# Macaron layer: top-two routed experts, block-local attention, routed experts again

A Trainium2 kernel in raw Bass, and a series of changes to it. Each change is traced through the code, then its result is given.

The kernel runs a routed feed-forward layer, attention, and a second routed feed-forward layer over 32 tiles of 128 tokens held in `X`. In the first layer group 0 goes through all eight experts densely, and the other seven groups are sent by `pool` as indirect DMAs into `xs`; in the second layer all eight groups are sent. For each layer `ffn(ph)`, with `results(ph)` on `pool`, runs on five queues at once: `sync` loads slots from `xs`, the tensor engine transposes and multiplies, the scalar and vector engines gate, and `pool` scatters the results to `ys`. PSUM is one tensor `PS` of eight banks whose names (`ROUTER`, `HPS`, `XTP`, `BBANK`, `M0`, `M1`) reuse the same banks in different stages. Everything is ordered by hand with counting semaphores: 16 per DMA, 1 per engine instruction.

## The inputs

The reference program's inputs, by name, type and shape:

~~~text
L0_attn_x: float32 [16, 256, 128]
L0_attn_Wq: float32 [128, 128]
L0_attn_bq: float32 [128]
L0_attn_Wk: float32 [128, 128]
L0_attn_bk: float32 [128]
L0_attn_Wv: float32 [128, 128]
L0_attn_bv: float32 [128]
L0_attn_Wo: float32 [128, 128]
L0_attn_bo: float32 [128]
L0_ffn_router_scale: float32 [128]
L0_ffn_router_w: float32 [128, 8]
L0_ffn_gating_w: float32 [8, 2, 256, 128]
L0_ffn_linear_w: float32 [8, 256, 128]
L0_ffn_per_expert_scale: float32 [8]
~~~

## The kernel

This version passes the check below. Parts that the changes do not touch are left out, as marked.

~~~python
from contextlib import ExitStack
import concourse.bass as bass
from concourse import mybir
F32 = mybir.dt.float32
I32 = mybir.dt.int32
U32 = mybir.dt.uint32
ALU = mybir.AluOpType
ACT = mybir.ActivationFunctionType
AX_X = mybir.AxisListType.X
P = 128
NSEQ, L, D = 16, 256, 128
T = NSEQ * L // P
TG = 4
GROUPS = T // TG
H, DH, W = 16, 8, 64
C = L // W
TS = L // P
ROWS32 = 32
HG = P // ROWS32
HQ = H // HG
KINDS = 4
QRING = 6
KRING = 3
LEAD, TAIL = 8, 7
MASKED = -1e9
E, HID, TOPK = 8, 256, 2
GW = 2 * HID
EW = GW + 2 * D
REGION = NSEQ * L + P
RING = 4
XRING = 2 * RING
SLOTS = -(-((NSEQ * L * TOPK + E * (P - 1)) // P) // XRING) * XRING
SPARE = SLOTS - NSEQ * L * TOPK // P + 1
DENSE = 0
ORDER = (1, 0, 2, 3, 4, 5, 6, 7)
SENT = tuple(g for g in ORDER if g != DENSE)
PHASE_SLOTS = (-(-((len(SENT) * TG * P * TOPK + E * (P - 1)) // P) // XRING) * XRING, SLOTS)
FIRST = (0, PHASE_SLOTS[0])
WRITTEN = (2, 1)
SENDS = (16 * TG * TOPK * len(SENT), 16 * TG * TOPK * (len(SENT) + GROUPS))
ROWS = E * REGION + SPARE * P
FILLERS = E + SPARE
PARTS = 4
DIRECT = 2
BOUNDED = "computed on chip from counts that add up to the tokens"
SCALE = float(DH) ** -0.5
LN_EPS, RMS_EPS = 1e-5, 1e-6
def need(eng, sem, value):
    if not (isinstance(value, int) and value <= 0):
        eng.wait_ge(sem, value)
class Steps:
    def __init__(self, eng, sem):
        self.eng, self.sem, self.base, self.n = eng, sem, 0, 0
# ... lines 54 to 57 left out
    def later(self, ins):
        self.n += 1
        ins.then_inc(self.sem, 1)
    def wait(self):
        self.eng.wait_ge(self.sem, self.base + self.n)
    def enter(self, index, first, per):
        self.outside = self.base + self.n
        self.base, self.n, self.per = self.outside + (index - first) * per, 0, per
    def leave(self, times):
        assert self.n == self.per, f"steps in the body: {self.n}, not {self.per}"
        self.base, self.n = self.outside + times * self.per, 0
def macaron(nc, x, wq, bq, wk, bk, wv, bv, wo, bo, rscale, rw, experts, pes, consts, picks, out):
    xs = nc.dram_tensor("xs_rows", [ROWS, D + 1], F32, kind="Internal").ap()
    ys = nc.dram_tensor("ys_rows", [TOPK * NSEQ * L + FILLERS * P, D], F32, kind="Internal").ap()
# ... lines 72 to 74 left out
    with ExitStack() as ctx:
        def sb(name, shape, dt=F32):
            return ctx.enter_context(nc.sbuf_tensor(name, shape, dt))
        def sem(name):
            return ctx.enter_context(nc.semaphore(name))
        X = sb("X", [P, T, D])
        EXP = sb("EXP", [P, E * EW])
        WQ, WK, WV, WO = [sb(name, [P, D]) for name in ("WQ", "WK", "WV", "WO")]
        BQ, BK = sb("BQ", [P, 1]), sb("BK", [P, 1])
        BQS, TINY = sb("BQS", [P, 1]), sb("TINY", [P, 1])
        BV, BVB, BO = sb("BV", [P, 1]), sb("BVB", [P, P]), sb("BO", [P, D])
        RS, RW, RWS = sb("RS", [P, 1]), sb("RW", [P, E]), sb("RWS", [P, E])
        PES = sb("PES", [P, E])
        CN = sb("CN", [P, consts.shape[1]])
        o = 0
        parts = []
        for n in (P, P, P, HQ, E, E, E * (TG * GROUPS + 1), SLOTS * E, E * E, SLOTS, T, FILLERS):
            parts.append(CN[:, o:o + n])
            o += n
        IDN, BEFORE, ONES, HMASK, IOTA, REG0, KTH, SIOTA, TRI, SROW, TOKEN, FROW = parts
        PICKS = sb("PICKS", [P, picks.shape[1]])
        SEL = PICKS[:, 0:(KINDS + 2) * P].rearrange("p (v k) -> p v k", k=P)
        QS = sb("QS", [P, 2, L])
        QM = sb("QM", [P, QRING, 2, HQ, W])
        K = sb("K", [P, KRING, L])
        VM = sb("VM", [P, KRING, 3, H * ROWS32])
        MB = [sb(f"MB{i}", [P, P]) for i in range(2)]
        PT = [sb(f"PT{i}", [P, HG, KINDS * P]) for i in range(2)]
        MOP = [sb(f"MOP{i}", [P, 3, P]) for i in range(2)]
        PVS, RD, OS = sb("PVS", [P, HG, P]), sb("RD", [P, H]), sb("OS", [P, H, DH])
        CW = sb("CW", [P, T, TOPK])
        NHALF, REPS, EULER = sb("NHALF", [P, T]), sb("REPS", [P, T]), sb("EULER", [P, T])
        FILL = sb("FILL", [P, FILLERS, D + 1])
        ALL, LN, RT = [{m: sb(f"{m}_{which}", [P, n]) for m in ("mean", "var", "vareps", "rstd", "msq", "stok", "shift")}
                       for which, n in (("all", T), ("ln", TG), ("rt", TG))]
        BST, BSTR = sb("BST", [P, T // PARTS, 6]), sb("BSTR", [P, TG, 6])
        MSUM, MDIF, M2S = [sb(name, [P, T // PARTS]) for name in ("MSUM", "MDIF", "M2S")]
        XN = sb("XN", [P, TOPK, GROUPS, TG, D + 1])
        XNT = sb("XNT", [P, TG * P])
        LGS, TOP = sb("LGS", [P, TG, E]), sb("TOP", [P, TG, E])
        TIX = sb("TIX", [P, TG, E], U32)
        OH = sb("OH", [P, TOPK, T, E])
        IND = sb("IND", [P, TG, E])
        DL, EX, WZ = sb("DL", [P, T]), sb("EX", [P, T]), sb("WZ", [P, T])
        OHP, PK = sb("OHP", [P, TOPK, TG, E]), sb("PK", [P, TOPK * T])
        BT = sb("BT", [P, TG + 1, E])
        OHD = sb("OHD", [P, TOPK * T, E])
        IDX = sb("IDX", [P, GROUPS, TOPK, TG], U32)
        YG = sb("YG", [P, TOPK, TG, D])
        CNT, NT, END = sb("CNT", [P, E]), sb("NT", [P, E]), sb("END", [P, E])
        CMP = sb("CMP", [P, E * (TG * GROUPS + 1)])
        SLT = sb("SLT", [P, SLOTS * E])
        EID, ST0 = sb("EID", [P, SLOTS]), sb("ST0", [P, SLOTS])
        ROWI, WOFI, TAILI = sb("ROWI", [P, SLOTS], I32), sb("WOFI", [P, SLOTS], I32), sb("TAILI", [P, E], I32)
        XS = sb("XS", [P, XRING, D + 1])
        XST = [sb(f"XST{i}", [P, P]) for i in range(2)]
        GA = [sb(f"GA{i}", [P, HID]) for i in range(2)]
        AV = [sb(f"AV{i}", [P, HID]) for i in range(2)]
        WG = [sb(f"WG{i}", [P, GW]) for i in range(2)]
        YO = sb("YO", [P, XRING, D])
        DW, DA = sb("DW", [P, TG, E]), sb("DA", [P, TG, E])
        XA = sb("XA", [P, TG, D])
        XAT = sb("XAT", [P, L])
        PS = ctx.enter_context(nc.psum_tensor("PS", [P, 8, 512], F32))
        HPS = [PS[:, i, :] for i in range(2)]
        XTP = [PS[:, 2 + i, 0:P] for i in range(2)]
        YPS = [PS[:, 6 + i, 0:D] for i in range(2)]
        ABANK = [PS[:, i, :] for i in range(2)]
        BBANK = [PS[:, 2 + i, :] for i in range(HG)]
        M0, M1 = PS[:, 6, :], PS[:, 7, :]
        EARLY = PS[:, 4, :]
        ROUTER = [PS[:, 4, :], PS[:, 5, :], PS[:, 6, :]]
        XD = PT[1][:, 2, :]
        DG = [PT[0][:, 2 * i:2 * i + 2, :] for i in range(2)]
        DV = [PT[1][:, 0:2, :], QM[:, 0:2, :, :, :].rearrange("p r h a q -> p r (h a q)")]
        DY = PS[:, 7, :]
        x_loaded = [sem(f"x_loaded{h}") for h in range(PARTS)]
        w_loaded, e_loaded, xs_zeroed = sem("w_loaded"), sem("e_loaded"), sem("xs_zeroed")
        consts_set = sem("consts_set")
        pool_consts = sem("pool_consts")
        dve_step, act_step, pool_step = sem("dve_step"), sem("act_step"), sem("pool_step")
        var_ready, rstd_ready, stok_ready = sem("var_ready"), sem("rstd_ready"), sem("stok_ready")
        diff_ready, exp_ready = sem("diff_ready"), sem("exp_ready")
        xn_ready, rt_done, xnt_ready = sem("xn_ready"), sem("rt_done"), sem("xnt_ready")
        lg_done, ind_ready, px_done = sem("lg_done"), sem("ind_ready"), sem("px_done")
        lg_used, px_used = sem("lg_used"), sem("px_used")
        idx_ready = sem("idx_ready")
        scattered = sem("scattered")
        tails_ready = sem("tails_ready")
        table_ready, tails_zeroed = sem("table_ready"), sem("tails_zeroed")
        xs_in = [sem(f"xs_in{i}") for i in range(XRING)]
        ys_out = [sem(f"ys_out{i}") for i in range(XRING)]
        xt_done, xst_ready, h_done = sem("xt_done"), sem("xst_ready"), sem("h_done")
        gelu_done, av_ready, wg_ready = sem("gelu_done"), sem("av_ready"), sem("wg_ready")
        y_done, yo_ready = sem("y_done"), sem("yo_ready")
        yg_in, yg_used = [[sem(f"{name}{c}") for c in range(TOPK)] for name in ("yg_in", "yg_used")]
        results_in, combined = [sem(f"results_in{g}") for g in range(GROUPS)], sem("combined")
        cw_ready, weighted = sem("cw_ready"), sem("weighted")
        fill_ready, xn2_ready = sem("fill_ready"), sem("xn2_ready")
        lnvar_ready, lnrstd_ready = sem("lnvar_ready"), sem("lnrstd_ready")
        lnshift_ready, bo_ready, bo_added = sem("lnshift_ready"), sem("bo_ready"), sem("bo_added")
        shift_ready = sem("shift_ready")
        bv_spread, bvo_done = sem("bv_spread"), sem("bvo_done")
        xa_ready, vx_done, xat_ready, v_ready = sem("xa_ready"), sem("vx_done"), sem("xat_ready"), sem("v_ready")
        vm_ready, vm_zeroed = [sem(f"vm_ready{i}") for i in range(KRING)], sem("vm_zeroed")
        qk_done, q_ready, k_ready, qm_ready = sem("qk_done"), sem("q_ready"), sem("k_ready"), sem("qm_ready")
        s23_done, r2_done, r3_done = sem("s23_done"), sem("r2_done"), sem("r3_done")
        m23_ready, m01_ready, mt_done, mt_ready = sem("m23_ready"), sem("m01_ready"), sem("mt_done"), sem("mt_ready")
        p01_ready, p23_ready, pv_done, pvs_ready = sem("p01_ready"), sem("p23_ready"), sem("pv_done"), sem("pvs_ready")
        to_done, os_ready, res_done = sem("to_done"), sem("os_ready"), sem("res_done")
        picks_loaded = sem("picks_loaded")
        totals_read = sem("totals_read")
        shifts_ready, dense_exp = sem("shifts_ready"), sem("dense_exp")
        dense_first, dense_second, dense_gelu = sem("dense_first"), sem("dense_second"), sem("dense_gelu")
        dense_gated, dense_down, dense_added = sem("dense_gated"), sem("dense_down"), sem("dense_added")
        stored, groups_sent, tiles_sent = sem("stored"), sem("groups_sent"), sem("tiles_sent")
        WEIGHT_LOADS = 12
        def tiles(g, n=TG):
            return bass.ds(g * TG, n)
        def group(i, ahead):
            g, r = divmod(i + ahead, TG)
            return g if r == 0 and 0 <= g < GROUPS else None
        def part_tiles(h):
            return slice(h * T // PARTS, (h + 1) * T // PARTS)
        def blk(t):
            return 0 <= t < T
        def seq(s):
            return 0 <= s < NSEQ
        def two_halves(bank, v):
            return bank[:, v * P:(v + 1) * P].rearrange("p (a q) -> p a q", q=W)
        def moved(i):
            return [n for n, t in enumerate((i, i - 3, i - 4)) if blk(t)]
        block = ctx.enter_context(nc.Block())
        @block.sync
        def _(sp):
            for h in range(PARTS):
                sp.dma_start(X[:, part_tiles(h), :], x_tiles[:, part_tiles(h), :]).then_inc(x_loaded[h], 16)
            for dst, src in ((CN, consts), (RS, rscale), (RW, rw), (PES, pes), (WQ, wq), (WK, wk), (WV, wv),
                             (BQ, bq), (BK, bk), (BV, bv), (BO, bo)):
                sp.dma_start(dst[:, :], src).then_inc(w_loaded, 16)
            sp.dma_start(WO[:, :], wo).then_inc(w_loaded, 16)
            sp.dma_start(PICKS[:, :], picks).then_inc(picks_loaded, 16)
            sp.dma_start(EXP[:, :], experts).then_inc(e_loaded, 16)
            sp.wait_ge(fill_ready, 1)
            sp.dma_start(xs[E * REGION:ROWS, :].rearrange("(n p) d -> p n d", p=P), FILL[:, E:, :]).then_inc(xs_zeroed, 16)
            def row_at(reg, entry, high):
                sp.load(reg, entry)
                return nc.s_assert_within(sp.snap(reg), min_val=0, max_val=high, skip_runtime_bounds_check_because=BOUNDED)
            row_regs = [sp.alloc_register(f"row{r}") for r in range(XRING)]
            def ffn(ph):
                sp.wait_ge(tails_ready, ph + 1)
                for e in range(E):
                    r = row_at(row_regs[e], TAILI[0:1, e:e + 1], ROWS - P)
                    sp.dma_start(xs[bass.ds(r, P), :], FILL[:, e, :]).then_inc(tails_zeroed, 16)
                sp.wait_ge(table_ready, ph + 1)
                sp.wait_ge(tails_zeroed, 16 * E * (ph + 1))
                sp.wait_ge(xs_zeroed, 16)
                sp.wait_ge(scattered, SENDS[ph])
                def load(i, r):
                    need(sp, ys_out[r], 16 * (i + FIRST[ph] // XRING))
                    row = row_at(row_regs[r], ROWI[0:1, bass.ds(i * XRING + r, 1)], ROWS - P)
                    sp.dma_start(XS[:, r, :], xs[bass.ds(row, P), :]).then_inc(xs_in[r], 16)
                for r in range(XRING):
                    load(0, r)
                with sp.Fori(1, PHASE_SLOTS[ph] // XRING) as i:
                    for r in range(XRING):
                        load(i, r)
                for r in range(XRING):
                    sp.wait_ge(ys_out[r], 16 * ((FIRST[ph] + PHASE_SLOTS[ph]) // XRING))
            def load_results(g, c):
                need(sp, yg_used[c], g - 1)
                sp.dma_start(YG[:, c, :, :], ys_tiles[:, c, tiles(g), :]).then_inc(yg_in[c], 16)
# ... lines 247 to 255 left out
            for i in range(T):
                if (g := group(i, 8)) is not None and g + 1 < GROUPS:
                    for c in range(TOPK):
                        load_results(g + 1, c)
                if i % TS == 0 and seq(i // TS + 1):
                    middle_values(i // TS + 1)
            ffn(1)
# ... lines 263 to 274 left out
        def _(pool):
# ... lines 276 to 292 left out
            def exponentials(ph):
                pool.wait_ge(diff_ready, GROUPS * (ph + 1))
                some = slice(0 if ph else TG, T)
                pool.tensor_tensor(EX[:, some], EULER[:, some], DL[:, some], ALU.pow).then_inc(exp_ready, 1)
            def dense_exponentials():
                pool.wait_ge(diff_ready, ORDER.index(DENSE) + 1)
                pool.tensor_tensor(EX[:, tiles(DENSE)], EULER[:, 0:TG], DL[:, tiles(DENSE)], ALU.pow).then_inc(dense_exp, 1)
            def start_route(k):
                pool.wait_ge(idx_ready, k + 1)
                pool.wait_ge(xn2_ready, k + 1)
                pool.sem_inc(groups_sent, 1)
            def send_tile(place, i):
                for c in range(TOPK):
                    pool.indirect_dma_start(xs, bass.IndirectOffsetOnAxis(ap=IDX[:, place, c, i:i + 1], axis=0),
                                            XN[:, c, place, i, :], None).then_inc(scattered, 16)
            def route(k, place):
                start_route(k)
                for i in range(TG):
                    send_tile(place, i)
            def results(ph):
                def result(i, r):
                    pool.wait_ge(yo_ready, FIRST[ph] + i * XRING + r + 1)
                    pool.sem_inc(tiles_sent, 1)
                    pool.indirect_dma_start(ys, bass.IndirectOffsetOnAxis(ap=XS[:, r, D:D + 1].bitcast(U32), axis=0),
                                            YO[:, r, :], None).then_inc(ys_out[r], 16)
                for s in range(WRITTEN[ph] * XRING):
                    result(s // XRING, s % XRING)
                    if ph == 0 and s == 3:
                        attention_scales(DENSE)
                    if ph == 0 and s == 14:
                        mask_queries(0)
                with pool.Fori(WRITTEN[ph], PHASE_SLOTS[ph] // XRING) as i:
                    for r in range(XRING):
                        result(i, r)
            def part_scales(h):
                pool.wait_ge(var_ready, h + 1)
                router_scales(ALL, part_tiles(h), h)
# ... lines 330 to 357 left out
            def attend(i):
                if i % TS == 0 and seq(i // TS + 1):
                    mask_queries(i // TS + 1)
                if i == 0:
# ... lines 362 to 370 left out
                if 0 <= g < GROUPS - 1:
                    if part == 0:
                        start_route(len(SENT) + g)
                    send_tile(g, part)
                if group(i, -10) == GROUPS - 1:
                    route(len(SENT) + GROUPS - 1, GROUPS - 1)
            for k, g in enumerate(SENT):
                if k == 1:
                    dense_exponentials()
# ... lines 380 to 387 left out
        def _(pe):
            offsets = [pe.alloc_register(f"weight_offset{r}") for r in range(RING)]
            def transposes_of_router(k, place, bank):
                pe.wait_ge(xn_ready, TG * (k + 1))
                need(pe, xnt_ready, k)
                for i in range(TG):
                    ins = pe.transpose(bank[:, i * P:(i + 1) * P], XN[:, 0, place, i, 0:D], IDN)
                ins.then_inc(rt_done, 1)
            def logits(k, bank, rows=XNT):
                need(pe, lg_used, k)
                pe.wait_ge(xnt_ready, k + 1)
                for i in range(TG):
                    ins = pe.matmul(bank[:, i * E:(i + 1) * E], rows[:, i * P:(i + 1) * P], RWS[:, :],
                                    start=True, stop=True)
                ins.then_inc(lg_done, 1)
            def prefixes(k, bank, last):
                need(pe, px_used, k)
                pe.wait_ge(ind_ready, k + 1)
                pe.matmul(bank[:, 0:TG * E], BEFORE, IND[:, :, :].rearrange("p t e -> p (t e)"), start=True, stop=False)
                ins = pe.matmul(bank[:, 0:TG * E], ONES, BT[:, 0:TG, :].rearrange("p t e -> p (t e)"), start=False, stop=True)
                if last:
                    ins = pe.matmul(bank[:, TG * E:(TG + 1) * E], ONES, BT[:, TG, :], start=True, stop=True)
                ins.then_inc(px_done, 1)
            def ffn(ph):
                b, n = FIRST[ph], PHASE_SLOTS[ph]
                pe.wait_ge(table_ready, ph + 1)
                def transpose_in(s, r, rounds):
                    pe.wait_ge(xs_in[r], 16 * (rounds + 1 + b // XRING))
                    pe.transpose(XTP[r % 2], XS[:, r, 0:D], IDN).then_inc(xt_done, 1)
                def load_offset(s, r):
                    pe.load(offsets[r % RING], WOFI[0:1, bass.ds(s, 1)])
                def gates(s, r):
                    pe.wait_ge(xst_ready, b + s + 1)
                    pe.wait_ge(wg_ready, b + s + 1)
                    for c in range(GW // P):
                        ins = pe.matmul(HPS[r % 2][:, c * P:(c + 1) * P], WG[r % 2][:, c * P:(c + 1) * P],
                                        XST[r % 2][:, :], start=True, stop=True)
                    ins.then_inc(h_done, 1)
                def down(s, r):
                    pe.wait_ge(av_ready, b + s + 1)
                    if isinstance(s, int) and s == n - 1:
                        pe.wait_ge(yo_ready, b + s - 1)
                    o = nc.s_assert_within(pe.snap(offsets[r % RING]), min_val=0, max_val=(E - 1) * EW,
                                           skip_runtime_bounds_check_because=BOUNDED)
                    for c in range(2):
                        ins = pe.matmul(YPS[r % 2], AV[r % 2][:, c * P:(c + 1) * P],
                                        EXP[:, bass.ds(o + (GW + c * D), D)], start=(c == 0), stop=(c == 1))
                    ins.then_inc(y_done, 1)
                def step(i, r):
                    s = i * XRING + r
                    last = isinstance(s, int) and s == n - 1
                    if not last:
                        transpose_in(s + 1, (r + 1) % XRING, i + (r + 1) // XRING)
                    gates(s, r)
                    if not (isinstance(s, int) and s == 0):
                        down(s - 1, (r - 1) % XRING)
                    load_offset(s, r)
                    if last:
                        down(s, r)
                transpose_in(0, 0, 0)
                for s in range(WRITTEN[ph] * XRING):
                    if ph == 0 and s == 0:
                        pe.wait_ge(dense_added, TG * E)
                    step(s // XRING, s % XRING)
                    if ph == 0 and s in (10, 12, 14):
                        i = s // 2 - 9
                        stage_bank_free(i)
                        stage(i, EARLY)
                with pe.Fori(WRITTEN[ph], n // XRING - 1) as i:
                    for r in range(XRING):
                        step(i, r)
                for r in range(XRING):
                    step(n // XRING - 1, r)
            def strip(a):
                return slice(a * ROWS32, (a + 1) * ROWS32)
            def window(t, a, v):
                first = max(t % TS * 2 + v // 2 - 1, 0) * W
                return K[strip(a), t // TS % KRING, first:first + 2 * W]
            def own_twice(t, a):
                return K[strip(a), t // TS % KRING, 0:W].unsqueeze(1).broadcast_to([ROWS32, 2, W])
            def queries(t, a, v):
                return QM[strip(a), t % QRING, v // 2, v % 2 * 2:v % 2 * 2 + 2, :].rearrange("p h q -> p (h q)")
            def score(t, a, v):
                if t % TS == 0 and v // 2 == 0:
                    return pe.matmul(two_halves(ABANK[a % 2], v), queries(t, a, v), own_twice(t, a), start=True, stop=True)
                return pe.matmul(ABANK[a % 2][:, v * P:(v + 1) * P], queries(t, a, v), window(t, a, v), start=True, stop=True)
            def score_t(t, a, v):
                return pe.matmul(BBANK[a][:, v * P:(v + 1) * P], window(t, a, v), queries(t, a, v), start=(v == 0), stop=False,
                                 skip_group_check=True)
# ... lines 477 to 497 left out
            def round_two(i):
                j = i - 1
                if not blk(j):
                    return
                need(pe, p23_ready, j)
                pe.wait_ge(mt_ready, j + 1)
                for v in range(KINDS):
                    less_max(j, 0, v)
                    less_max(j, 1, v)
                    score_t(j, 2, v)
                    ins = score_t(j, 3, v)
                ins.then_inc(r2_done, 1)
# ... lines 510 to 532 left out
            def stage(i, bank=M0):
# ... lines 534 to 546 left out
                elif seq(s):
                    pe.wait_ge(xat_ready, s + 1)
                    pe.matmul(bank[:, 0:L], WQ[:, :], XAT[:, :], start=True, stop=True)
                    pe.matmul(bank[:, L:2 * L], WK[:, :], XAT[:, :], start=True, stop=True).then_inc(qk_done, 1)
            def small_moves(i):
                for n in moved(i):
                    if n == 0:
                        ins = pe.transpose(M0[:, 0:P], MB[i % 2][:, :], IDN)
                    if n == 1:
                        pe.wait_ge(os_ready, i - 2)
                        ins = pe.transpose(M0[:, P:2 * P], OS[:, :, :].rearrange("p h v -> p (h v)"), IDN)
                    if n == 2:
                        pe.wait_ge(mt_ready, i)
                        ins = pe.matmul(M0[:, 2 * P:3 * P], MOP[(i - 1) % 2][:, 1, :], WO[:, :], start=True, stop=True)
                ins.then_inc(mt_done, 1)
            def to_tokens(t):
                pe.wait_ge(pvs_ready, t + 1)
                for b in range(HG):
                    ins = pe.transpose(M1[:, b * P:(b + 1) * P], PVS[:, b, :], IDN)
                ins.then_inc(to_done, 1)
            def router_part(i):
                if any(group(i, -lag) is not None for lag in (8, 9, 10)):
                    pe.wait_ge(*((pvs_ready, i - 1) if blk(i - 2) else (os_ready, T)))
                if (g := group(i, -8)) is not None:
                    pe.wait_ge(px_used, len(SENT) + g)
                    transposes_of_router(GROUPS + g, g, M1)
                if (g := group(i, -9)) is not None:
                    logits(GROUPS + g, M1)
                if (g := group(i, -10)) is not None:
                    prefixes(len(SENT) + g, M1, g == GROUPS - 1)
            def router_part_used(i):
                if (g := group(i, -8)) is not None:
                    pe.wait_ge(xnt_ready, GROUPS + g + 1)
                if (g := group(i, -9)) is not None:
                    pe.wait_ge(lg_used, GROUPS + g + 1)
                if (g := group(i, -10)) is not None:
                    pe.wait_ge(px_used, len(SENT) + g + 1)
            def values(t):
                s, a = t // TS, t % TS
                pe.wait_ge(p23_ready, t + 1)
                if a == 0:
                    pe.wait_ge(v_ready, s + 1)
                else:
                    pe.wait_ge(vm_ready[s % KRING], 16 * 2 * (s // KRING + 1))
                need(pe, os_ready, t)
                for b in range(HG):
                    p = PT[t % 2][:, b, :].rearrange("p (r h q) -> p r h q", r=2, q=W)
                    out = two_halves(M1, b)
                    for r in (None,) if a == 0 else (0, 1):
                        w = 0 if a == 0 else 2 if r == 0 else 1
                        for h in range(HQ):
                            o = (b * HQ + h) * ROWS32
                            v = VM[:, s % KRING, w, o:o + ROWS32]
                            if r is None:
                                ins = pe.matmul(out[strip(h), :, :], v, p[:, :, h, :], start=True, stop=True)
                            else:
                                ins = pe.matmul(out[strip(h), r, :], v, p[:, r, h, :], start=True, stop=True)
                ins.then_inc(pv_done, 1)
            def attend(i):
                round_one(i)
                stage_bank_free(i)
                if blk(i):
                    need(pe, m01_ready, i + 1)
                if moved(i):
                    small_moves(i)
                if blk(i - 2):
                    values(i - 2)
                round_two(i)
                router_part(i)
                round_three(i)
                if moved(i):
                    pe.wait_ge(mt_ready, i + 1)
                stage(i)
                if blk(i - 2):
                    router_part_used(i)
                    to_tokens(i - 2)
            pe.wait_ge(w_loaded, 16 * WEIGHT_LOADS)
            pe.wait_ge(consts_set, 1)
            pe.wait_ge(bv_spread, 1)
            pe.matmul(M1[:, 0:D], BVB[:, :], WO[:, :], start=True, stop=True).then_inc(bvo_done, 1)
            rows_bank, logits_bank, prefixes_bank = ROUTER
            def dense_gates(e, second):
                if second:
                    need(pe, dense_gated, e)
                else:
                    need(pe, dense_gelu, e)
                for c in (2, 3) if second else (0, 1):
                    ins = pe.matmul(PS[:, c, :], EXP[:, e * EW + c * P:e * EW + (c + 1) * P], XD, start=True, stop=True)
                ins.then_inc(dense_second if second else dense_first, 1)
            def dense_products(e):
                pe.wait_ge(dense_gated, e + 1)
                need(pe, dense_added, TG * e)
                for i in range(TG):
                    for c in range(2):
                        o = e * EW + GW + c * D
                        ins = pe.matmul(DY[:, i * D:(i + 1) * D], DV[e % 2][:, c, i * P:(i + 1) * P], EXP[:, o:o + D],
                                        start=(c == 0), stop=(c == 1))
                ins.then_inc(dense_down, 1)
            def dense_step(k):
                if 0 <= k - 2 < E:
                    dense_products(k - 2)
                if 0 <= k - 1 < E:
                    dense_gates(k - 1, False)
                    dense_gates(k - 1, True)
            def router_rows(k):
                transposes_of_router(k, ORDER[k], rows_bank)
                logits(k, logits_bank, XD if ORDER[k] == DENSE else XNT)
            router_rows(0)
            router_rows(1)
            for k, g in enumerate(ORDER):
                if g != DENSE:
                    prefixes(SENT.index(g), prefixes_bank, k == GROUPS - 1)
                if 1 < k + 1 < GROUPS and k > 0:
                    router_rows(k + 1)
                if k == 1:
                    pe.wait_ge(e_loaded, 16)
                    pe.wait_ge(bo_ready, 1)
                dense_step(k)
            for k in range(GROUPS, E + 2):
                dense_step(k)
            pe.wait_ge(px_used, len(SENT))
            ffn(0)
            pe.wait_ge(v_ready, 1)
            pe.wait_ge(xat_ready, 2)
            pe.wait_ge(yo_ready, PHASE_SLOTS[0])
            pe.wait_ge(picks_loaded, 16)
            for i in range(-1, T + TAIL):
                attend(i)
            pe.wait_ge(px_used, len(SENT) + GROUPS)
            ffn(1)
        @block.scalar
        def _(act):
            def router_rows(k, bank, rows):
                act.wait_ge(rt_done, k + 1)
                need(act, lg_done, k)
                act.copy(rows, bank).then_inc(xnt_ready, 1)
            def second_rows(place):
                act.copy(XN[:, 1, place, :, 0:D], XN[:, 0, place, :, 0:D]).then_inc(xn2_ready, 1)
            def ffn(ph):
                b, n = FIRST[ph], PHASE_SLOTS[ph]
                def rows(s, r):
                    act.wait_ge(xt_done, b + s + 1)
                    need(act, h_done, b + s - 1)
                    act.copy(XST[r % 2][:, :], XTP[r % 2]).then_inc(xst_ready, 1)
                def gelu(s, r):
                    act.wait_ge(h_done, b + s + 1)
                    need(act, av_ready, b + s - 1)
                    act.activation(GA[r % 2][:, :], HPS[r % 2][:, 0:HID], ACT.Gelu_apprx_tanh).then_inc(gelu_done, 1)
                def step(s, r):
                    if not (isinstance(s, int) and s == n - 1):
                        rows(s + 1, r + 1)
                    gelu(s, r)
                act.activation(TINY[:, :], BQ[:, :], ACT.Gelu_apprx_tanh).then_inc(act_step, 1)
                rows(0, 0)
                written = WRITTEN[ph] * XRING
                for s in range(written):
                    step(s, s % RING)
                    if ph == 0 and s in (7, 8):
                        attention_rows(DENSE, s - 7)
                    if ph == 0 and s in (11, 13, 15):
                        stage((s - 1) // 2 - 9, EARLY)
                with act.Fori(written // RING, n // RING - 1) as i:
                    for r in range(RING):
                        step(i * RING + r, r)
                for s in range(n - RING, n):
                    step(s, s % RING)
            def spread_values(s, bank):
                to = VM[:, s % KRING, 0:TS, :].rearrange("p a (x c) -> p (a x) c", c=ROWS32)[:, :, 0:DH]
                return act.copy(to, bank[:, 0:L].rearrange("p (x v) -> p x v", v=DH))
            def probabilities(t, half):
                return act.activation(PT[t % 2][:, 2 * half:2 * half + 2, :], PS[:, 2 + 2 * half:4 + 2 * half, :], ACT.Exp)
            def stage(i, bank=M0):
                s, odd = (i + 1) // TS + 1, (i + 1) % TS
# ... lines 720 to 732 left out
            def normalised(dst, t, st, a):
                return act.activation(dst, X[:, t, :], ACT.Identity, bias=st["shift"][:, a:a + 1], scale=st["rstd"][:, a:a + 1])
# ... lines 735 to 740 left out
            def router_inputs(g):
                act.wait_ge(shift_ready, g + 1)
                act.wait_ge(scattered, SENDS[0])
                for a in range(TG):
                    normalised(XN[:, 0, g, a, 0:D], g * TG + a, RT, a).then_inc(xn_ready, 1)
            def attend(i):
# ... lines 747 to 759 left out
                if blk(i - 2):
                    act.wait_ge(pv_done, i - 1)
                    act.copy(PVS[:, :, :].rearrange("p b q -> p (b q)"), M1).then_inc(pvs_ready, 1)
                if blk(i - 1):
                    act.wait_ge(r2_done, i)
# ... lines 765 to 770 left out
                stage(i)
            act.wait_ge(w_loaded, 16 * WEIGHT_LOADS)
            act.mul(BQS[:, :], BQ[:, :], SCALE).then_inc(act_step, 1)
            act.wait_ge(act_step, 1)
# ... lines 775 to 779 left out
            def dense_gate(e):
                act.wait_ge(dense_first, e + 1)
                need(act, dense_gated, e - 1)
                act.activation(DG[e % 2], PS[:, 0:2, :], ACT.Gelu_apprx_tanh).then_inc(dense_gelu, 1)
            router_rows(0, ROUTER[0], XNT[:, :])
            second_rows(ORDER[0])
# ... lines 786 to 810 left out
        def _(dve):
            step = Steps(dve, dve_step)
            offsets = [dve.alloc_register(f"columns_offset{r}") for r in range(RING)]
            def row_stats(g, bst):
                for i in range(TG):
                    step.later(dve.bn_stats(bst[:, i, :], X[:, g * TG + i, :]))
# ... lines 817 to 837 left out
            def normalise(dst, t, st, a):
                return dve.tensor_scalar(dst, X[:, t, :], st["mean"][:, a], st["rstd"][:, a],
                                         ALU.subtract, ALU.mult)
# ... lines 841 to 844 left out
            def largest_two(g):
# ... lines 846 to 848 left out
                for i in range(TG):
                    step.later(dve.max_index(TIX[:, i, :], TOP[:, i, :], LGS[:, i, :]))
            def one_hot(g, counted=True, last=False):
                step.wait()
                for c in range(TOPK):
# ... lines 854 to 890 left out
            def table(ph):
                n = TG * GROUPS + 1
                step.wait()
                dve.tensor_copy(END[:, :], (M1 if ph else ROUTER[2])[:, TG * E:(TG + 1) * E]).then_inc(totals_read, 1)
                dve.wait_ge(totals_read, ph + 1)
                dve.tensor_copy(TAILI[:, :], END[:, :]).then_inc(tails_ready, 1)
# ... lines 897 to 920 left out
            def region_starts():
                step(dve.tensor_scalar(BT[:, 0, :], REG0, 1.0 / P, None, ALU.mult))
            def ffn(ph):
                b, n = FIRST[ph], PHASE_SLOTS[ph]
                def gate(s, r):
                    dve.wait_ge(gelu_done, b + s + 1)
                    need(dve, y_done, b + s - 1)
                    dve.tensor_tensor(AV[r % 2][:, :], HPS[r % 2][:, HID:GW], GA[r % 2][:, :], ALU.mult)\
                        .then_inc(av_ready, 1)
                def gate_columns(s, r):
                    dve.load(offsets[r % RING], WOFI[0:1, bass.ds(s, 1)])
                    o = nc.s_assert_within(dve.snap(offsets[r % RING]), min_val=0, max_val=(E - 1) * EW,
                                           skip_runtime_bounds_check_because=BOUNDED)
                    dve.tensor_copy(WG[r % 2][:, :], EXP[:, bass.ds(o, GW)]).then_inc(wg_ready, 1)
                def result(s, r, i):
                    dve.wait_ge(y_done, b + s + 1)
                    need(dve, ys_out[r], 16 * (i + b // XRING))
                    dve.tensor_copy(YO[:, r, :], YPS[r % 2]).then_inc(yo_ready, 1)
                def ffn_round(i):
                    for r in range(XRING):
                        s = i * XRING + r
                        fixed = isinstance(s, int)
                        if not (fixed and s + 1 >= n):
                            gate(s + 1, r + 1)
                        result(s, r, i)
                        if not (fixed and s + 3 >= n):
                            gate_columns(s + 3, r + 3)
                        if ph == 0 and fixed and s < 2:
                            dve.wait_ge(dense_added, TG * E)
                            input_stats(DENSE, s)
                        if ph == 0 and fixed and s == 2:
                            moments(LN, slice(0, TG), -1.0).then_inc(lnvar_ready, 1)
                dve.wait_ge(table_ready, ph + 1)
                dve.wait_ge(e_loaded, 16)
                gate_columns(0, 0)
                gate_columns(1, 1)
                if ph == 0:
                    dense_sums(E + 2)
                gate(0, 0)
                gate_columns(2, 2)
                for i in range(WRITTEN[ph]):
                    ffn_round(i)
                with dve.Fori(WRITTEN[ph], n // XRING - 1) as i:
                    ffn_round(i)
                ffn_round(n // XRING - 1)
            def combine(g, c):
# ... lines 967 to 970 left out
                for i in range(TG):
                    last = i == TG - 1
                    weighted_sum(g * TG + i, YG[:, c, i, :], c).then_inc(yg_used[c] if last else dve_step, 1)
                    step.n += not last
            def input_stats(g, half):
# ... lines 976 to 982 left out
            def weighted_sum(t, y, c):
                return dve.scalar_tensor_tensor(out=X[:, t, :], in0=y, scalar=CW[:, t, c:c + 1], in1=X[:, t, :],
                                                op0=ALU.mult, op1=ALU.add)
# ... lines 986 to 1002 left out
            def maxima(t, first):
                out = MB[t % 2][:, first * ROWS32:(first + 2) * ROWS32].rearrange("p (a c) -> p a c", a=2)[:, :, 0:KINDS]
                return dve.tensor_reduce(out, PS[:, 0:2, :].rearrange("p a (v k) -> p a v k", k=P), AX_X, ALU.max, negate=True)
# ... lines 1006 to 1011 left out
            def attend(i):
# ... lines 1013 to 1055 left out
                if (g := group(i, -8)) is not None:
                    dve.wait_ge(scattered, SENDS[0])
                    row_ids(g, g)
                if (g := group(i, -9)) is not None:
# ... lines 1060 to 1102 left out
            def dense_rows(k):
                if 0 <= k - 2 < E:
                    dense_gated_rows(k - 2)
# ... lines 1106 to 1117 left out
            def dense_gated_rows(e):
                dve.wait_ge(dense_second, e + 1)
                dve.wait_ge(dense_gelu, e + 1)
                dve.tensor_tensor(DV[e % 2], PS[:, 2:4, :], DG[e % 2], ALU.mult).then_inc(dense_gated, 1)
            def dense_sum(e):
                dve.wait_ge(dense_down, e + 1)
# ... lines 1124 to 1128 left out
            for h in range(PARTS - 1):
                part_stats(h)
            dve.wait_ge(w_loaded, 16 * WEIGHT_LOADS)
            dve.tensor_copy(BVB[:, :], BV[:, :].broadcast_to([P, P])).then_inc(bv_spread, 1)
            region_starts()
            dve.wait_ge(pool_consts, 1)
# ... lines 1135 to 1141 left out
            for k in range(GROUPS):
                first_route(k)
                if k == 0:
                    dve.wait_ge(bvo_done, 1)
                    dve.tensor_tensor(BO[:, :], BO[:, :], M1[:, 0:D], ALU.add).then_inc(bo_ready, 1)
                if k == 1:
                    part_shifts(PARTS - 1)
# ... lines 1149 to 1164 left out
def kernel(L0_attn_x, L0_attn_Wq, L0_attn_bq, L0_attn_Wk, L0_attn_bk, L0_attn_Wv, L0_attn_bv, L0_attn_Wo,
# ... lines 1166 to 1170 left out
    def rows(v):
        return np.ascontiguousarray(np.broadcast_to(np.asarray(v)[None, :], (P, len(v))))
# ... lines 1173 to 1181 left out
    consts = np.concatenate([
        np.eye(P), part[:, None] < part[None, :], np.ones((P, P)), query_mask,
        np.tile(np.arange(E), (P, 1)), np.tile(np.arange(E) * REGION, (P, 1)),
        np.tile(np.arange(n_k) * P, (P, E)), np.tile(np.repeat(np.arange(SLOTS), E), (P, 1)),
        np.tile((np.arange(E)[None, :] <= np.arange(E)[:, None]).reshape(-1), (P, 1)),
        np.tile(np.arange(SLOTS), (P, 1)), part[:, None] + np.arange(T) * P,
# ... lines 1188 to 1199 left out
    aps = {n: nc.dram_tensor(n, a.shape, F32, kind="ExternalInput").ap() for n, a in arrays.items()}
    out = nc.dram_tensor("out", (NSEQ * L, D), F32, kind="ExternalOutput").ap()
# ... lines 1202 to 1205 left out
~~~

## The check

Each version is built for the chip and then run in the instruction-level simulator with its race detector on. The run must end, and the outputs must be finite and agree with the reference within bounds. A version can fail by a data race (a PSUM bank conflict among them), a semaphore race, a deadlock, NaN or inf, wrong values, a read of memory that it has not written, or a refusal by the build. The simulator fills memory that was never written with NaN and refuses most reads of bytes that still belong to an earlier tile.

## Change 1, to the kernel above

~~~diff
--- before.py
+++ after.py
@@ -408,9 +408,14 @@
                 if last:
                     ins = pe.matmul(bank[:, TG * E:(TG + 1) * E], ONES, BT[:, TG, :], start=True, stop=True)
                 ins.then_inc(px_done, 1)
+            def keep_busy(n):
+                for _ in range(n):
+                    pe.matmul(PS[:, 5, :], IDN, EXP[:, 0:4 * P], start=True, stop=True)
             def ffn(ph):
                 b, n = FIRST[ph], PHASE_SLOTS[ph]
                 pe.wait_ge(table_ready, ph + 1)
+                pe.wait_ge(scattered, SENDS[ph] - 2 * 16)
+                keep_busy(5 if ph else 4)
                 def transpose_in(s, r, rounds):
                     pe.wait_ge(xs_in[r], 16 * (rounds + 1 + b // XRING))
                     pe.transpose(XTP[r % 2], XS[:, r, 0:D], IDN).then_inc(xt_done, 1)
@@ -609,6 +614,8 @@
                     need(pe, m01_ready, i + 1)
                 if moved(i):
                     small_moves(i)
+                if i in (-1, 0):
+                    keep_busy(2 if i == 0 else 1)
                 if blk(i - 2):
                     values(i - 2)
                 round_two(i)
@@ -665,6 +672,7 @@
             for k in range(GROUPS, E + 2):
                 dense_step(k)
             pe.wait_ge(px_used, len(SENT))
+            keep_busy(3)
             ffn(0)
             pe.wait_ge(v_ready, 1)
             pe.wait_ge(xat_ready, 2)
~~~

The change adds matmuls whose results are not used, written to `PS[:, 5, :]`, before and inside `ffn` and early in `attend`, and a tensor-engine wait on `scattered`. Two things are to be checked: whether bank 5 holds nothing still to be read and has no other engine in it wherever `keep_busy` runs, and whether `SENDS[ph] - 2 * 16` is a sound value to wait for with several transfers counting on `scattered`.

`PS[:, 5, :]` is `ROUTER[1]`, the logits bank, and later `BBANK[3]`. Before `keep_busy(3)` the tensor engine waits for `px_used` at 7, and `prefixes` had waited for `ind_ready`, experts chosen from those logits. `ffn` uses banks 0 to 3, 6 and 7, and bank 4 as `EARLY`. In `attend`, `round_two` returns at steps -1 and 0, so tile 0's `score_t` into bank 5 comes at step 1. Before `ffn(1)`, `values(31)` has waited for `p23_ready` at 32. Bank 5 is free in each place.

`SENDS[0]` is 16 * 4 * 2 * 7 = 896, from 56 sends on `scattered`, so the new wait asks for 864, which is 54 sends' worth. The last group alone issues eight sends after one `start_route`, with no wait between them. The Trainium skill's DMA page has sixteen engines each add 1 as their share lands, so 864 can be made by many different subsets of the 56.

Nothing after this wait relies on it, since `transpose_in` waits on `xs_in[r]`, so a chip would not be harmed. The race detector still refuses the tensor engine's wait on `scattered`.

Verdict: it fails with a semaphore race.

Result: the version failed with a semaphore race.

~~~text
SemaphoreRace: PE (I-1971) waits for semaphore $126 scattered >= 864, which can be met by Pool (I-797) (incremented it to 16), Pool (I-800) (incremented it to 32), Pool (I-803) (incremented it to 48), Pool (I-806) (incremented it to 64), Pool (I-809) (incremented it to 80), Pool (I-812) (incremented it to 96), Pool (I-815) (incremented it to 112), Pool (I-818) (incremented it to 128), Pool (I-826) (incremented it to 144), Pool (I-829) (incremented it to 160), Pool (I-832) (incremented it to 176), Pool (I-835) (incremented it to 192), Pool (I-838) (incremented it to 208), Pool (I-841) (incremented it to 224), Pool (I-844) (incremented it to 240), Pool (I-847) (incremented it to 256), Pool (I-853) (incremented it to 272), Pool (I-856) (incremented it to 288), Pool (I-859) (incremented it to 304), Pool (I-862) (incremented it to 320), Pool (I-865) (incremented it to 336), Pool (I-868) (incremented it to 352), Pool (I-871) (incremented it to 368), Pool (I-874) (incremented it to 384), Pool (I-880) (incremented it to 400), Pool (I-883) (incremented it to 416), Pool (I-886) (incremented it to 432), Pool (I-889) (incremented it to 448), Pool (I-892) (incremented it to 464), Pool (I-895) (incremented it to 480), Pool (I-898) (incremented it to 496), Pool (I-901) (incremented it to 512),  [cut]
~~~

## Change 2, to the kernel above

~~~diff
--- before.py
+++ after.py
@@ -169,6 +169,7 @@
         y_done, yo_ready = sem("y_done"), sem("yo_ready")
         yg_in, yg_used = [[sem(f"{name}{c}") for c in range(TOPK)] for name in ("yg_in", "yg_used")]
         results_in, combined = [sem(f"results_in{g}") for g in range(GROUPS)], sem("combined")
+        nearly_sent = sem("nearly_sent")
         cw_ready, weighted = sem("cw_ready"), sem("weighted")
         fill_ready, xn2_ready = sem("fill_ready"), sem("xn2_ready")
         lnvar_ready, lnrstd_ready = sem("lnvar_ready"), sem("lnrstd_ready")
@@ -308,6 +309,8 @@
             def route(k, place):
                 start_route(k)
                 for i in range(TG):
+                    if i == TG - 1 and k in (len(SENT) - 1, len(SENT) + GROUPS - 1):
+                        pool.sem_inc(nearly_sent, 1)
                     send_tile(place, i)
             def results(ph):
                 def result(i, r):
@@ -408,9 +411,14 @@
                 if last:
                     ins = pe.matmul(bank[:, TG * E:(TG + 1) * E], ONES, BT[:, TG, :], start=True, stop=True)
                 ins.then_inc(px_done, 1)
+            def keep_busy(n):
+                for _ in range(n):
+                    pe.matmul(PS[:, 5, :], IDN, EXP[:, 0:4 * P], start=True, stop=True)
             def ffn(ph):
                 b, n = FIRST[ph], PHASE_SLOTS[ph]
                 pe.wait_ge(table_ready, ph + 1)
+                pe.wait_ge(nearly_sent, ph + 1)
+                keep_busy(5 if ph else 4)
                 def transpose_in(s, r, rounds):
                     pe.wait_ge(xs_in[r], 16 * (rounds + 1 + b // XRING))
                     pe.transpose(XTP[r % 2], XS[:, r, 0:D], IDN).then_inc(xt_done, 1)
@@ -665,6 +673,7 @@
             for k in range(GROUPS, E + 2):
                 dense_step(k)
             pe.wait_ge(px_used, len(SENT))
+            keep_busy(3)
             ffn(0)
             pe.wait_ge(v_ready, 1)
             pe.wait_ge(xat_ready, 2)
~~~

The change adds matmuls with unused results into `PS[:, 5, :]` before and inside `ffn`, the latter behind a new semaphore `nearly_sent` that `route` increments. Two things are to be checked: whether `route` increments `nearly_sent` once per phase without itself depending on the tensor engine's wait, and whether every earlier access to bank 5 by another engine is finished when `keep_busy` writes it.

`route` sends tiles 0 to 2 and, for `k` of 6 or 14, runs `pool.sem_inc(nearly_sent, 1)` before tile 3. With `len(SENT)` of 7, index 6 ends the pool's `SENT` loop, and 14 is the `route` call under `group(i, -10) == GROUPS - 1`. One sequencer makes both increments in program order, so 1 and 2 each have one meaning. `start_route` needs `idx_ready` at 7 and 15, which rest on `prefixes(6, ...)` and `prefixes(14, ...)`. The tensor engine issues both, and waits for `px_used` at 7 and 15, before the matching `ffn`. The new wait therefore feeds none of its own inputs.

Bank 5 is first `logits_bank`. `prefixes(6, ...)` waits for `ind_ready`, experts chosen from the last logits, ahead of `keep_busy(3)`. `ffn` itself uses banks 0 to 4, 6 and 7. In attention the bank is `BBANK[3]`, read by `probabilities`; `values(31)` waits for `p23_ready` at 32 before `ffn(1)`.

The Trainium skill's PSUM page says that a first matmul clears the whole bank's written bits on the quadrants that it writes, so `score_t` with `start=(v == 0)`, which writes all four, inherits nothing from `keep_busy`.

Verdict: it passes the check.

Result: the version passed the check.

## Change 3, on top of change 2

~~~diff
--- before.py
+++ after.py
@@ -417,7 +417,7 @@
             def ffn(ph):
                 b, n = FIRST[ph], PHASE_SLOTS[ph]
                 pe.wait_ge(table_ready, ph + 1)
-                pe.wait_ge(nearly_sent, ph + 1)
+                pe.wait_ge(scattered, SENDS[ph] - 2 * 16)
                 keep_busy(5 if ph else 4)
                 def transpose_in(s, r, rounds):
                     pe.wait_ge(xs_in[r], 16 * (rounds + 1 + b // XRING))
@@ -617,6 +617,8 @@
                     need(pe, m01_ready, i + 1)
                 if moved(i):
                     small_moves(i)
+                if i in (-1, 0):
+                    keep_busy(2 if i == 0 else 1)
                 if blk(i - 2):
                     values(i - 2)
                 round_two(i)
~~~

The change makes the tensor engine's `ffn` wait on `scattered` at two transfers short of `SENDS[ph]` instead of on `nearly_sent`, and adds `keep_busy` calls to `attend`. Two things are to be checked: whether bank 5 is free of live scores at steps -1 and 0, and whether a wait for `SENDS[ph] - 2 * 16` has a definite meaning while several transfers increment `scattered`.

Bank 5 is `BBANK[3]` in attention, and `round_two(i)` writes it for tile `j = i - 1` through `score_t(j, 3, v)`. At steps -1 and 0, `j` is -2 and -1, `blk(j)` is false, and the function returns. Tile 0's scores enter the bank at step 1, opened by `start=(v == 0)`, after both new `keep_busy` calls. The router logits that the bank held earlier were consumed before the wait for `px_used` at 7. No live score is overwritten.

On `scattered`, `send_tile` issues two indirect DMAs of 16 increments each, four tiles per group and seven groups: 56 DMAs and `SENDS[0]` = 896. The wait asks for 864. The pool does not stop at the 54th DMA; `start_route` waits only for `idx_ready` and `xn2_ready`, and a group's eight sends follow one another without a wait. Their engines post increments independently, so 864 can stand for any 54 complete sends or for partial shares of all 56.

No later read relies on this wait, since `transpose_in` has `xs_in[r]`, so a chip's data would be unharmed. The detector's rule is broken at the tensor engine's wait on `scattered`.

Verdict: it fails with a semaphore race.

Result: the version failed with a semaphore race.

~~~text
SemaphoreRace: PE (I-1973) waits for semaphore $126 scattered >= 864, which can be met by Pool (I-797) (incremented it to 16), Pool (I-800) (incremented it to 32), Pool (I-803) (incremented it to 48), Pool (I-806) (incremented it to 64), Pool (I-809) (incremented it to 80), Pool (I-812) (incremented it to 96), Pool (I-815) (incremented it to 112), Pool (I-818) (incremented it to 128), Pool (I-826) (incremented it to 144), Pool (I-829) (incremented it to 160), Pool (I-832) (incremented it to 176), Pool (I-835) (incremented it to 192), Pool (I-838) (incremented it to 208), Pool (I-841) (incremented it to 224), Pool (I-844) (incremented it to 240), Pool (I-847) (incremented it to 256), Pool (I-853) (incremented it to 272), Pool (I-856) (incremented it to 288), Pool (I-859) (incremented it to 304), Pool (I-862) (incremented it to 320), Pool (I-865) (incremented it to 336), Pool (I-868) (incremented it to 352), Pool (I-871) (incremented it to 368), Pool (I-874) (incremented it to 384), Pool (I-880) (incremented it to 400), Pool (I-883) (incremented it to 416), Pool (I-886) (incremented it to 432), Pool (I-889) (incremented it to 448), Pool (I-892) (incremented it to 464), Pool (I-895) (incremented it to 480), Pool (I-898) (incremented it to 496), Pool (I-901) (incremented it to 512),  [cut]
~~~

## Change 4, on top of change 2

~~~diff
--- before.py
+++ after.py
@@ -417,8 +417,6 @@
             def ffn(ph):
                 b, n = FIRST[ph], PHASE_SLOTS[ph]
                 pe.wait_ge(table_ready, ph + 1)
-                pe.wait_ge(nearly_sent, ph + 1)
-                keep_busy(5 if ph else 4)
                 def transpose_in(s, r, rounds):
                     pe.wait_ge(xs_in[r], 16 * (rounds + 1 + b // XRING))
                     pe.transpose(XTP[r % 2], XS[:, r, 0:D], IDN).then_inc(xt_done, 1)
@@ -617,6 +615,8 @@
                     need(pe, m01_ready, i + 1)
                 if moved(i):
                     small_moves(i)
+                if i in (-1, 0):
+                    keep_busy(2 if i == 0 else 1)
                 if blk(i - 2):
                     values(i - 2)
                 round_two(i)
~~~

The change removes the wait on `nearly_sent` and the `keep_busy` call from the tensor engine's `ffn`, and adds `keep_busy` calls to `attend` at steps -1 and 0. Two things are to be checked: whether `ffn` is still ordered after its inputs with `nearly_sent` incremented but never waited for, and whether `PS[:, 5, :]` holds nothing live when `attend` overwrites it.

`transpose_in` waits for `xs_in[r]` at `16 * (rounds + 1 + b // XRING)` before it reads `XS`, and `sync` issues those loads only after `sp.wait_ge(scattered, SENDS[ph])`, with 896 and then 1920. Those are the full counts of 56 and 120 sends; `router_inputs` makes the second layer's rows only once 896 has been reached. `gates` waits for `xst_ready` and `wg_ready`, and `down` for `av_ready`. The removed lines guarded none of these reads. `nearly_sent` still climbs to 2, and an increment without a waiter holds up no engine.

In `attend`, bank 5 is `BBANK[3]`. `round_two` takes `j = i - 1` and returns at steps -1 and 0, so `score_t(0, 3, v)` runs first at step 1, where its `v == 0` matmul has `start=True` and discards what `keep_busy` left. On the scalar side the wait for `r2_done` stands under `blk(i - 1)`, so tile 0's probabilities also belong to step 1 onwards.

The old logits in the bank were consumed before `px_used` reached 7. `stage` with `EARLY` uses bank 4. `IDN` and `EXP` were awaited through `w_loaded` and `e_loaded`.

Verdict: it passes the check.

Result: the version passed the check.

## Change 5, on top of change 4

~~~diff
--- before.py
+++ after.py
@@ -309,8 +309,6 @@
             def route(k, place):
                 start_route(k)
                 for i in range(TG):
-                    if i == TG - 1 and k in (len(SENT) - 1, len(SENT) + GROUPS - 1):
-                        pool.sem_inc(nearly_sent, 1)
                     send_tile(place, i)
             def results(ph):
                 def result(i, r):
@@ -417,6 +415,8 @@
             def ffn(ph):
                 b, n = FIRST[ph], PHASE_SLOTS[ph]
                 pe.wait_ge(table_ready, ph + 1)
+                pe.wait_ge(nearly_sent, ph + 1)
+                keep_busy(5 if ph else 4)
                 def transpose_in(s, r, rounds):
                     pe.wait_ge(xs_in[r], 16 * (rounds + 1 + b // XRING))
                     pe.transpose(XTP[r % 2], XS[:, r, 0:D], IDN).then_inc(xt_done, 1)
~~~

The change removes the increment of `nearly_sent` from `route` and puts the wait on `nearly_sent` and a `keep_busy` call back into the tensor engine's `ffn`. Two things are to be checked: whether the matmuls into `PS[:, 5, :]` in `ffn` find that bank free of other engines' accesses, and whether some instruction brings `nearly_sent` to `ph + 1` in each phase.

In `ffn`, `HPS` covers banks 0 and 1, `XTP` banks 2 and 3, `YPS` banks 6 and 7, and `EARLY` bank 4. The logits in bank 5 are consumed before `px_used` reaches 7, and the last scores before `values(31)` passes `p23_ready` at 32. `keep_busy` in `ffn` finds the bank free in both phases.

`nearly_sent` starts at 0. In the version it starts from, one line adds to it, `pool.sem_inc(nearly_sent, 1)` in `route`, and this diff deletes that line. `pe.wait_ge(nearly_sent, ph + 1)` asks for 1 in `ffn(0)`, so the tensor engine stops in front of the `keep_busy` matmuls there and never reaches `transpose_in(0, 0, 0)`.

`xt_done` therefore stays 0, and the scalar engine halts in `rows(0, 0)`, which needs 1. `gelu_done` stays 0, so the vector engine halts in `gate(0, 0)`. No `result` follows, `yo_ready` stays 0, and the pool halts at its first `result`. `ys_out[0]` stays 0, and `sync` halts in `load(1, 0)`, which needs 16. Every queue is parked.

Verdict: it deadlocks.

Result: the version deadlocked.

~~~text
DeadlockException: Deadlock detected!
simulate(): machine quiescent with 27 timeline(s) still parked — deadlock:
  The program has branches, so an instruction said to be still to come may never run.
  Core 0: PE is stuck at I-1971 (Matmult, kernel.py:414): nearly_sent (Sem167) is 0 and must be >= 1. Nothing found on this core adds to it.
  Core 0: ACT is stuck at I-7026 (TensorCopy, kernel.py:699):
~~~
